# A change to a kernel

A Trainium2 kernel in Tile for eight cores. Each change is traced through the code before it is run; then its result is given, and at the end why.

## The inputs

From the reference program:

~~~python
kernel_name = 'mk_conv_seq_d2_conv_nchw512_3912d8'
~~~

The reference program's inputs, by name, type and shape, before any split over the cores:

~~~text
x: bfloat16 [8, 512, 32, 32]
L0_conv_Wq: bfloat16 [512, 512]
L0_conv_bq: bfloat16 [512]
L0_conv_Wk: bfloat16 [512, 512]
L0_conv_bk: bfloat16 [512]
L0_conv_Wv: bfloat16 [512, 512]
L0_conv_bv: bfloat16 [512]
L0_conv_Wo: bfloat16 [512, 512]
L0_conv_bo: bfloat16 [512]
L0_conv_Wsp: bfloat16 [8, 512]
L0_conv_bsp: bfloat16 [8]
L0_conv_Wse1: bfloat16 [32, 512]
L0_conv_bse1: bfloat16 [32]
L0_conv_Wse2: bfloat16 [512, 32]
L0_conv_bse2: bfloat16 [512]
L0_conv_gamma: bfloat16 [512]
L0_conv_beta: bfloat16 [512]
L1_conv_PE: bfloat16 [32, 32, 32]
L1_conv_Wq: bfloat16 [256, 512]
L1_conv_bq: bfloat16 [256]
L1_conv_Wk: bfloat16 [256, 512]
L1_conv_bk: bfloat16 [256]
L1_conv_Wv: bfloat16 [512, 512]
L1_conv_bv: bfloat16 [512]
L1_conv_W1: bfloat16 [512, 512]
L1_conv_b1: bfloat16 [512]
L1_conv_W2: bfloat16 [512, 512]
L1_conv_b2: bfloat16 [512]
~~~

## The kernel

This version passes the check below.

~~~python
import math
import numpy as np
from concourse import mybir
BF = mybir.dt.bfloat16
F32 = mybir.dt.float32
AF = mybir.ActivationFunctionType
OP = mybir.AluOpType
AX = mybir.AxisListType
NT = 8
CT = 4
H = 8
def input_shard_spec():
    return {"x": (("core_a", "core_b", "hbm"), None, None, None)}
def _pool_tables():
    n = np.arange(1024)
    r, c = n // 32, n % 32
    pm = np.zeros((1024, 49), np.float32)
    up = np.zeros((49, 1024), np.float32)
    for i in range(7):
        r0, r1 = math.floor(i * 32 / 7), math.ceil((i + 1) * 32 / 7)
        for j in range(7):
            c0, c1 = math.floor(j * 32 / 7), math.ceil((j + 1) * 32 / 7)
            pm[(r >= r0) & (r < r1) & (c >= c0) & (c < c1), i * 7 + j] = 1.0
    cell = (r * 7 // 32) * 7 + (c * 7 // 32)
    up[cell, n] = 1.0
    return pm, up
def kernel(tc, ins, outs):
    nc = tc.nc
    out = outs[0]
    pm_np, up_np = _pool_tables()
    import ml_dtypes
    pm_d = nc.inline_tensor(np.ascontiguousarray(pm_np.reshape(8, 128, 49).transpose(1, 0, 2)), name="pm_tab")
    up_d = nc.inline_tensor(up_np.astype(ml_dtypes.bfloat16), name="up_tab")
    id_d = nc.inline_tensor(np.eye(128).astype(ml_dtypes.bfloat16), name="id_tab")
    rep_d = nc.inline_tensor(np.tile(np.eye(32), (1, 4)).astype(ml_dtypes.bfloat16), name="rep_tab")
    from contextlib import ExitStack
    with ExitStack() as es:
        cp = es.enter_context(tc.sbuf_pool(name="const", bufs=1))
        wp = es.enter_context(tc.sbuf_pool(name="work", bufs=1))
        ep = es.enter_context(tc.sbuf_pool(name="epool", bufs=6))
        sp = es.enter_context(tc.sbuf_pool(name="small", bufs=2))
        ps_s = es.enter_context(tc.psum_pool(name="ps_s", bufs=2))
        ps_av = es.enter_context(tc.psum_pool(name="ps_av", bufs=1))
        ps_pj = es.enter_context(tc.psum_pool(name="ps_pj", bufs=2))
        xs = cp.tile([128, CT, 1024], BF, name="xs", tag="tA")
        xin = ins["x"].rearrange("b (t p) h w -> p (b t) (h w)", p=128)
        for t in range(CT):
            (nc.sync if t % 2 == 0 else nc.scalar).dma_start(out=xs[:, t, :], in_=xin[:, t, :])
        ident = cp.tile([128, 128], BF, name="ident")
        nc.scalar.dma_start(out=ident[:], in_=id_d[:, :])
        vecs = [
            ("L0_conv_bq", 4), ("L0_conv_bk", 4), ("L0_conv_bv", 4), ("L0_conv_bse2", 4),
            ("L0_conv_gamma", 4), ("L0_conv_beta", 4), ("L1_conv_b1", 4), ("L1_conv_b2", 4),
            ("L1_conv_bq", 2), ("L1_conv_bk", 2),
        ]
        nrow = sum(k for _, k in vecs)
        vrow = cp.tile([nrow, 128], BF, name="vrow")
        col = {}
        o = 0
        for name, k in vecs:
            nc.gpsimd.dma_start(out=vrow[o:o + k, :], in_=ins[name].rearrange("(k p) -> k p", p=128))
            col[name] = o
            o += k
        wsp = cp.tile([8, 512], BF, name="wsp")
        nc.gpsimd.dma_start(out=wsp[:], in_=ins["L0_conv_Wsp"][:, :])
        wse2 = cp.tile([128, CT, 32], BF, name="wse2")
        nc.gpsimd.dma_start(out=wse2[:], in_=ins["L0_conv_Wse2"].rearrange("(t p) j -> p t j", p=128))
        wse1 = cp.tile([32, 512], BF, name="wse1")
        nc.gpsimd.dma_start(out=wse1[:], in_=ins["L0_conv_Wse1"][:, :])
        bse1 = cp.tile([32, 1], BF, name="bse1")
        nc.gpsimd.dma_start(out=bse1[:], in_=ins["L0_conv_bse1"].rearrange("(p f) -> p f", f=1))
        rows = cp.tile([1, 512 * 3 + 8], BF, name="rows")
        for i, nm in enumerate(["L0_conv_bv", "L0_conv_bo", "L1_conv_bv"]):
            nc.gpsimd.dma_start(out=rows[:, 512 * i:512 * (i + 1)], in_=ins[nm].rearrange("(o f) -> o f", o=1))
        nc.gpsimd.dma_start(out=rows[:, 1536:1544], in_=ins["L0_conv_bsp"].rearrange("(o f) -> o f", o=1))
        pm = cp.tile([128, NT, 49], F32, name="pm")
        nc.gpsimd.dma_start(out=pm[:], in_=pm_d[:, :, :])
        up = cp.tile([49, 1024], BF, name="up")
        nc.gpsimd.dma_start(out=up[:], in_=up_d[:, :])
        rep = cp.tile([32, 128], BF, name="rep")
        nc.gpsimd.dma_start(out=rep[:], in_=rep_d[:, :])
        pe = cp.tile([32, 1024], BF, name="pe")
        nc.gpsimd.dma_start(out=pe[:], in_=ins["L1_conv_PE"].rearrange("d h w -> d (h w)"))
        wT = {}
        for nm in ["L0_conv_Wq", "L0_conv_Wk", "L0_conv_Wv", "L0_conv_Wo", "L1_conv_Wq", "L1_conv_Wk",
                   "L1_conv_Wv", "L1_conv_W1", "L1_conv_W2"]:
            ro = ins[nm].shape[0]
            w = cp.tile([128, CT, ro], BF, name="wT_" + nm)
            nc.sync.dma_start_transpose(out=w[:, :, :], in_=ins[nm][:, :])
            wT[nm] = w
        ones = cp.tile([1, 512], BF, name="ones")
        nc.vector.memset(ones[:], 1.0)
        vt_ps = ps_pj.tile([128, 512], BF, tag="pj")
        nc.tensor.transpose(vt_ps[:, 0:nrow], vrow[:, :], ident[0:nrow, 0:nrow])
        vcol = cp.tile([128, nrow], F32, name="vcol")
        nc.vector.tensor_copy(vcol[:], vt_ps[:, 0:nrow])
        w_ps = ps_pj.tile([128, 512], BF, tag="pj")
        for t in range(CT):
            nc.tensor.transpose(w_ps[:, t * 8:t * 8 + 8], wsp[:, t * 128:(t + 1) * 128], ident[0:8, 0:8])
            nc.tensor.transpose(w_ps[:, 64 + t * 32:64 + (t + 1) * 32], wse1[:, t * 128:(t + 1) * 128], ident[0:32, 0:32])
        wspT = cp.tile([128, CT, 8], BF, name="wspT")
        nc.vector.tensor_copy(wspT[:], w_ps[:, 0:32].rearrange("p (t k) -> p t k", t=CT))
        wse1T = cp.tile([128, CT, 32], BF, name="wse1T")
        nc.vector.tensor_copy(wse1T[:], w_ps[:, 64:192].rearrange("p (t k) -> p t k", t=CT))
        w2_ps = ps_pj.tile([128, 512], BF, tag="pj")
        for t in range(CT):
            nc.tensor.transpose(w2_ps[0:32, t * 128:(t + 1) * 128], wse2[:, t, :], ident[:, :])
        wse2T = cp.tile([32, 512], BF, name="wse2T")
        nc.vector.tensor_copy(wse2T[:], w2_ps[0:32, :])
        psum_x = cp.tile([128, CT], F32, name="psum_x")
        junk = wp.tile([128, 1024], BF, name="junk")
        for t in range(CT):
            if t % 2 == 0:
                nc.vector.tensor_reduce(psum_x[:, t:t + 1], xs[:, t, :], AX.X, OP.add)
            else:
                nc.scalar.activation(junk[:], xs[:, t, :], AF.Copy, accum_out=psum_x[:, t:t + 1])
        pooled = cp.tile([128, CT], BF, name="pooled")
        nc.vector.tensor_scalar(pooled[:], psum_x[:], 1.0 / 1024, None, OP.mult)
        h1_ps = ps_pj.tile([128, 512], F32, tag="pj")
        for t in range(CT):
            nc.tensor.matmul(h1_ps[0:32, 0:1], wse1T[:, t, :], pooled[:, t:t + 1], start=t == 0, stop=t == CT - 1)
        h1 = cp.tile([32, 1], BF, name="h1")
        nc.vector.tensor_scalar(h1[:], h1_ps[0:32, 0:1], bse1[:], 0.0, OP.add, OP.max)
        cw_ps = ps_pj.tile([128, 512], F32, tag="pj")
        for t in range(CT):
            nc.tensor.matmul(cw_ps[:, t:t + 1], wse2T[:, t * 128:(t + 1) * 128], h1[:], start=True, stop=True)
        cw = cp.tile([128, CT], F32, name="cw")
        b = col["L0_conv_bse2"]
        nc.vector.tensor_tensor(cw[:], cw_ps[:, 0:CT], vcol[:, b:b + CT], OP.add)
        nc.scalar.activation(cw[:], cw[:], AF.Tanh, scale=0.5)
        nc.vector.tensor_scalar(cw[:], cw[:], 0.5, 0.5, OP.mult, OP.add)
        xf = cp.tile([128, CT, 1024], BF, name="xf", tag="txf")
        for t in range(CT):
            nc.vector.tensor_scalar(xf[:, t, :], xs[:, t, :], cw[:, t:t + 1], None, OP.mult)
        xmean = cp.tile([128, CT], BF, name="xmean")
        nc.vector.tensor_tensor(xmean[:], pooled[:], cw[:], OP.mult)
        sp_ps = ps_pj.tile([128, 512], F32, tag="pj")
        for n in range(NT):
            for t in range(CT):
                nc.tensor.matmul(sp_ps[:, n * 8:n * 8 + 8], xs[:, t, n * 128:(n + 1) * 128], wspT[:, t, :],
                                 start=(n == 0 and t == 0), stop=False, skip_group_check=True)
            nc.tensor.matmul(sp_ps[:, n * 8:n * 8 + 8], ones[:, 0:128], rows[:, 1536:1544],
                             start=False, stop=True, skip_group_check=True)
        th = cp.tile([128, 64], F32, name="th")
        nc.scalar.activation(th[:], sp_ps[:, 0:64], AF.Tanh, scale=0.5)
        mg_ps = ps_pj.tile([128, 512], F32, tag="pj")
        for n in range(NT):
            nc.tensor.matmul(mg_ps[0:49, 0:8], pm[:, n, :], th[:, n * 8:n * 8 + 8], start=n == 0, stop=n == NT - 1)
        mgb = cp.tile([49, 8], BF, name="mgb")
        nc.vector.tensor_scalar(mgb[:], mg_ps[0:49, 0:8], 0.0, None, OP.is_gt)
        mt_ps = ps_pj.tile([128, 512], F32, tag="pj")
        for n in range(NT):
            nc.tensor.matmul(mt_ps[:, n * 8:n * 8 + 8], up[:, n * 128:(n + 1) * 128], mgb[:], start=True, stop=True)
        mtok = cp.tile([128, NT, H], F32, name="mtok")
        nc.vector.tensor_copy(mtok[:], mt_ps[:, 0:64].rearrange("p (n h) -> p n h", n=NT))
        minv = cp.tile([128, NT, H], F32, name="minv")
        nc.vector.tensor_scalar(minv[:], mtok[:], -1.0, 1.0, OP.mult, OP.add)
        mrow = cp.tile([8, 1024], BF, name="mrow")
        for c in range(2):
            mr_ps = ps_pj.tile([128, 512], F32, tag="pj")
            nc.tensor.matmul(mr_ps[0:8, :], mgb[:], up[:, c * 512:(c + 1) * 512], start=True, stop=True)
            nc.vector.tensor_scalar(mrow[:, c * 512:(c + 1) * 512], mr_ps[0:8, :], -1.0, 1.0, OP.mult, OP.add)
        qk = {}
        qd = {}
        for nm in "qk":
            qk[nm] = cp.tile([128, CT, 1024], BF, name=f"{nm}0", tag=f"t{nm}")
            qd[nm] = cp.tile([128, CT, 1024], BF, name=f"{nm}0d", tag=f"t{nm}d")
        def proj_qk0(t):
            for nm, w, bn in (("q", "L0_conv_Wq", "L0_conv_bq"), ("k", "L0_conv_Wk", "L0_conv_bk")):
                for c in range(2):
                    p = ps_pj.tile([128, 512], F32, tag="pj")
                    for ct in range(CT):
                        nc.tensor.matmul(p[:], wT[w][:, ct, t * 128:(t + 1) * 128], xf[:, ct, c * 512:(c + 1) * 512],
                                         start=ct == 0, stop=ct == CT - 1)
                    bc = col[bn] + t
                    nc.vector.tensor_scalar(qk[nm][:, t, c * 512:(c + 1) * 512], p[:], vcol[:, bc:bc + 1], None, OP.add)
                for j in range(2):
                    nc.sync.dma_start(out=qd[nm][64 * j:64 * j + 64, t, :], in_=qk[nm][64 - 64 * j:128 - 64 * j, t, :])
        v0 = cp.tile([128, NT, H, 66], BF, name="v0", tag="tv")
        def proj_v0(m):
            p = ps_pj.tile([128, 512], F32, tag="pj")
            for ct in range(CT):
                nc.tensor.matmul(p[:], xf[:, ct, m * 128:(m + 1) * 128], wT["L0_conv_Wv"][:, ct, :], start=ct == 0, stop=False)
            nc.tensor.matmul(p[:], ones[:, 0:128], rows[:, 0:512], start=False, stop=True)
            mb = mtok[:, m, :].unsqueeze(2).to_broadcast([128, H, 64])
            nc.vector.tensor_tensor(v0[:, m, :, 0:64], p[:].rearrange("p (h d) -> p h d", h=H), mb, OP.mult)
            nc.vector.tensor_copy(v0[:, m, :, 64:65], mtok[:, m, :].unsqueeze(2))
        proj_qk0(0)
        for m in range(NT):
            proj_v0(m)
        mv = cp.tile([128, CT, 8], BF, name="mv")
        nc.vector.memset(mv[:], 0.0)
        mv_ps = ps_pj.tile([128, 512], F32, tag="pj")
        for t in range(CT):
            for ct in range(CT):
                nc.tensor.matmul(mv_ps[:, t:t + 1], wT["L0_conv_Wv"][:, ct, t * 128:(t + 1) * 128], xmean[:, ct:ct + 1],
                                 start=ct == 0, stop=ct == CT - 1)
        for t in range(CT):
            for j in range(2):
                b = col["L0_conv_bv"] + t
                nc.vector.tensor_tensor(mv[64 * j:64 * j + 64, t, 2 * t + j:2 * t + j + 1], mv_ps[64 * j:64 * j + 64, t:t + 1],
                                        vcol[64 * j:64 * j + 64, b:b + 1], OP.add)
        u_ps = ps_pj.tile([128, 512], F32, tag="pj")
        for ct in range(CT):
            nc.tensor.matmul(u_ps[0:8, :], mv[:, ct, :], wT["L0_conv_Wo"][:, ct, :], start=ct == 0, stop=ct == CT - 1)
        u = cp.tile([8, 512], BF, name="u")
        nc.vector.tensor_copy(u[:], u_ps[0:8, :])
        at = cp.tile([128, NT, 512], BF, name="at", tag="tA")
        for h in range(H):
            t, j = divmod(h, 2)
            r0, r1 = 64 * j, 64 - 64 * j
            av = ps_av.tile([128, 2, 512], F32, tag="av")
            for m in range(NT):
                s = ps_s.tile([128, 1024], F32, tag="s")
                ms = slice(m * 128, (m + 1) * 128)
                nc.tensor.matmul(s[:, 0:512], qk["k"][r0:r0 + 64, t, ms], qk["q"][r0:r0 + 64, t, 0:512], start=True, stop=True)
                nc.tensor.matmul(s[:, 512:1024], qd["k"][r1:r1 + 64, t, ms], qd["q"][r1:r1 + 64, t, 512:1024], start=True, stop=True)
                e = ep.tile([128, 1024], BF, tag="e")
                nc.scalar.activation(e[:], s[:], AF.Exp, scale=0.125)
                for n in range(NT):
                    nc.tensor.matmul(av[:, n // 4, (n % 4) * 65:(n % 4) * 65 + 65], e[:, n * 128:(n + 1) * 128], v0[:, m, h, 0:65],
                                     start=(m == 0 and n % 4 == 0), stop=m == NT - 1, skip_group_check=True)
            avv = av[:, :, 0:260].rearrange("p b (n d) -> p b n d", n=4)
            den = sp.tile([128, NT], F32, tag="den")
            nc.vector.tensor_tensor(den[:].rearrange("p (b n) -> p b n", b=2), avv[:, :, :, 64],
                                    minv[:, :, h].rearrange("p (b n) -> p b n", b=2), OP.add)
            nc.vector.reciprocal(den[:], den[:])
            nc.vector.tensor_tensor(den[:], den[:], mtok[:, :, h], OP.mult)
            nc.vector.tensor_tensor(
                at[:, :, h * 64:(h + 1) * 64].rearrange("p (b n) d -> p b n d", b=2), avv[:, :, :, 0:64],
                den[:].rearrange("p (b n) -> p b n", b=2).unsqueeze(3).to_broadcast([128, 2, 4, 64]), OP.mult)
            if j == 0 and t < 3:
                proj_qk0(t + 1)
        X1 = cp.tile([128, CT, 1024], BF, name="X1")
        atT = cp.tile([128, CT, 1024], BF, name="atT", tag="tk")
        yn = cp.tile([128, NT, 512], BF, name="yn", tag="tq")
        def transpose_block(src, dst, half, ct, evac):
            p = ps_pj.tile([128, 512], BF, tag="pj")
            for n in range(4):
                nc.tensor.transpose(p[:, n * 128:(n + 1) * 128], src[:, half * 4 + n, ct * 128:(ct + 1) * 128], ident[:])
            evac(dst[:, ct, half * 512:(half + 1) * 512], p[:])
        for half in range(2):
            for ct in range(CT):
                transpose_block(at, atT, half, ct,
                                lambda d, p, ct=ct: (nc.vector.tensor_copy(d, p) if ct % 2 else nc.scalar.copy(d, p)))
            for n in range(half * 4, half * 4 + 4):
                ns = slice(n * 128, (n + 1) * 128)
                y = ps_pj.tile([128, 512], F32, tag="pj")
                nc.tensor.matmul(y[:], ones[:, 0:128], rows[:, 512:1024], start=True, stop=False, skip_group_check=True)
                nc.tensor.matmul(y[:], mrow[:, ns], u[:], start=False, stop=False, skip_group_check=True)
                for ct in range(CT):
                    nc.tensor.matmul(y[:, ct * 128:(ct + 1) * 128], xf[:, ct, ns], ident[:], start=False, stop=False, skip_group_check=True)
                for ct in range(CT):
                    nc.tensor.matmul(y[:], atT[:, ct, ns], wT["L0_conv_Wo"][:, ct, :], start=False, stop=ct == CT - 1, skip_group_check=True)
                st = sp.tile([128, 6], F32, tag="st")
                nc.vector.bn_stats(st[:], y[:])
                mvv = sp.tile([128, 2], F32, tag="mvv")
                nc.vector.bn_aggr(mvv[:], st[:])
                rs = sp.tile([128, 1], F32, tag="rs")
                ex = sp.tile([128, 1], F32, tag="ex")
                nc.gpsimd.memset(ex[:], -0.5)
                nc.vector.tensor_scalar(rs[:], mvv[:, 1:2], 1e-5, None, OP.add)
                nc.gpsimd.tensor_tensor(rs[:], rs[:], ex[:], OP.pow)
                nc.vector.tensor_scalar(yn[:, n, :], y[:], mvv[:, 0:1], rs[:], OP.subtract, OP.mult)
            for ct in range(CT):
                g = col["L0_conv_gamma"] + ct
                bt = col["L0_conv_beta"] + ct
                transpose_block(yn, X1, half, ct,
                                lambda d, p, g=g, bt=bt, ct=ct: (
                                    nc.vector.tensor_scalar(d, p, vcol[:, g:g + 1], vcol[:, bt:bt + 1], OP.mult, OP.add)
                                    if ct % 2 else nc.scalar.activation(d, p, AF.Identity, bias=vcol[:, bt:bt + 1], scale=vcol[:, g:g + 1])))
        q1 = {}
        q1d = {}
        for nm in "qk":
            q1[nm] = cp.tile([128, 2, 1024], BF, name=f"{nm}1")
            q1d[nm] = cp.tile([128, 2, 1024], BF, name=f"{nm}1d")
        def proj_qk1(t):
            for nm, w, bn in (("q", "L1_conv_Wq", "L1_conv_bq"), ("k", "L1_conv_Wk", "L1_conv_bk")):
                for c in range(2):
                    cs = slice(c * 512, (c + 1) * 512)
                    p = ps_pj.tile([128, 512], F32, tag="pj")
                    nc.tensor.matmul(p[:], rep[:], pe[:, cs], start=True, stop=False)
                    for ct in range(CT):
                        nc.tensor.matmul(p[:], wT[w][:, ct, t * 128:(t + 1) * 128], X1[:, ct, cs], start=False, stop=ct == CT - 1)
                    bc = col[bn] + t
                    nc.vector.tensor_scalar(q1[nm][:, t, cs], p[:], vcol[:, bc:bc + 1], None, OP.add)
                for j in range(2):
                    nc.sync.dma_start(out=q1d[nm][64 * j:64 * j + 64, t, :], in_=q1[nm][64 - 64 * j:128 - 64 * j, t, :])
        v1 = cp.tile([128, NT, 512], BF, name="v1", tag="txf")
        for t in range(2):
            proj_qk1(t)
        for m in range(NT):
            p = ps_pj.tile([128, 512], F32, tag="pj")
            for ct in range(CT):
                nc.tensor.matmul(p[:], X1[:, ct, m * 128:(m + 1) * 128], wT["L1_conv_Wv"][:, ct, :], start=ct == 0, stop=False)
            nc.tensor.matmul(p[:], ones[:, 0:128], rows[:, 1024:1536], start=False, stop=True)
            nc.vector.tensor_copy(v1[:, m, :], p[:])
        o1 = cp.tile([128, NT, 512], BF, name="o1", tag="tqd")
        sc1 = 1.0 / math.sqrt(32.0)
        for h in range(H):
            t, j = divmod(h, 4)
            r0 = 32 * j
            r1 = (r0 + 64) % 128
            av = ps_av.tile([128, 2, 512], F32, tag="av")
            for m in range(NT):
                s = ps_s.tile([128, 1024], F32, tag="s")
                ms = slice(m * 128, (m + 1) * 128)
                nc.tensor.matmul(s[:, 0:512], q1["k"][r0:r0 + 32, t, ms], q1["q"][r0:r0 + 32, t, 0:512], start=True, stop=True, tile_position=(r0, 0))
                nc.tensor.matmul(s[:, 512:1024], q1d["k"][r1:r1 + 32, t, ms], q1d["q"][r1:r1 + 32, t, 512:1024], start=True, stop=True, tile_position=(r1, 0))
                e = ep.tile([128, 1024], BF, tag="e")
                sm = sp.tile([128, 1], F32, tag="sm", bufs=8)
                nc.scalar.activation(e[:], s[:], AF.Exp, scale=sc1, accum_out=sm[:])
                nc.vector.reciprocal(sm[:], sm[:])
                vn = sp.tile([128, 64], BF, tag="vn", bufs=8)
                nc.vector.tensor_scalar(vn[:], v1[:, m, h * 64:(h + 1) * 64], sm[:], None, OP.mult)
                for n in range(NT):
                    nc.tensor.matmul(av[:, 0, n * 64:(n + 1) * 64], e[:, n * 128:(n + 1) * 128], vn[:],
                                     start=(m == 0 and n == 0), stop=m == NT - 1, skip_group_check=True)
            nc.vector.tensor_copy(o1[:, :, h * 64:(h + 1) * 64], av[:, 0, :].rearrange("p (n d) -> p n d", n=NT))
        oT = cp.tile([128, CT, 1024], BF, name="oT", tag="tkd")
        hm = cp.tile([128, CT, 1024], BF, name="hm", tag="tv")
        fin = cp.tile([128, CT, 1024], BF, name="fin")
        for half in range(2):
            hs = slice(half * 512, (half + 1) * 512)
            for ct in range(CT):
                transpose_block(o1, oT, half, ct,
                                lambda d, p, ct=ct: (nc.vector.tensor_copy(d, p) if ct % 2 else nc.scalar.copy(d, p)))
            for oc in range(CT):
                p = ps_pj.tile([128, 512], F32, tag="pj")
                for ct in range(CT):
                    nc.tensor.matmul(p[:], wT["L1_conv_W1"][:, ct, oc * 128:(oc + 1) * 128], oT[:, ct, hs], start=ct == 0, stop=ct == CT - 1)
                b = col["L1_conv_b1"] + oc
                nc.scalar.activation(hm[:, oc, hs], p[:], AF.Mish, bias=vcol[:, b:b + 1])
            for oc in range(CT):
                p = ps_pj.tile([128, 512], F32, tag="pj")
                for ct in range(CT):
                    nc.tensor.matmul(p[:], wT["L1_conv_W2"][:, ct, oc * 128:(oc + 1) * 128], hm[:, ct, hs], start=ct == 0, stop=ct == CT - 1)
                b = col["L1_conv_b2"] + oc
                nc.vector.scalar_tensor_tensor(fin[:, oc, hs], p[:], vcol[:, b:b + 1], X1[:, oc, hs], OP.add, OP.add)
        for half in range(2):
            hs = slice(half * 512, (half + 1) * 512)
            snd = cp.tile([128, CT * 512], BF, name=f"snd{half}", tag="tk")
            nc.vector.tensor_copy(snd[:].rearrange("p (t n) -> p t n", t=CT), fin[:, :, hs])
            every = cp.tile([128, 8, CT * 512], BF, name=f"every{half}", tag="every")
            with tc.collective(replica_groups=[list(range(8))], shared_outs=[every[:]], sems=1) as cc:
                (recv,) = cc.sems
                inc = cc.remote_dma_broadcast_einops(every[:], snd[:], remote_sem=recv, repeat="R p f -> S p R f")
                cc.wait_inc(recv, inc, acquire=[every[:]])
            for r in range(8):
                (nc.sync if r % 2 else nc.scalar).dma_start(
                    out=out[r].rearrange("(t p) h w -> p t (h w)", p=128)[:, :, hs],
                    in_=every[:, r, :].rearrange("p (t n) -> p t n", t=CT))
~~~

## The check

Each version is built for the chip and then run in the instruction-level simulator with its race detector on. The run must end, and the outputs must be finite and agree with the reference within bounds. A version can fail by a data race, a semaphore race, a deadlock, NaN or inf, wrong values, a read of memory that it has not written, or a refusal by the build. The simulator fills memory that was never written with NaN and refuses most reads of bytes that still belong to an earlier tile. Tile gives a tile its slot at its first write; tiles of one tag take their slots in the order in which the code first writes them, while other ready work may be reordered; a deadlock over slots is found when the kernel is built. The race detector takes semaphore waits and drains, with what follows from them, as order. Queue order serves between TensorE's matmuls and transposes, except in the row-tile case below; on another engine it does not order a compute instruction's write after an earlier compute instruction's read, whatever the distance. It also counts as data races, when nothing orders them, two engines on one PSUM bank and 32-partition quadrant, reads included; two matmuls from different row tiles of one tiling mode into one bank and quadrant; and two Pool instructions in which different Q7 cores both read or both write the same 16 partitions, the cores being counted from each operand's start partition. A wait on an engine's compute instruction covers its earlier compute instructions. Most reads of SBUF or PSUM bytes last written under another tensor's name are refused, padding included.

## Change 1, to the kernel above

~~~diff
--- before.py
+++ after.py
@@ -1,6 +1,7 @@
 import math
 import numpy as np
 from concourse import mybir
+from concourse.libnrt import PhysicalAddress, get_dma_mask_from_physical, logical_to_physical_core_id
 BF = mybir.dt.bfloat16
 F32 = mybir.dt.float32
 AF = mybir.ActivationFunctionType
@@ -24,6 +25,25 @@
     cell = (r * 7 // 32) * 7 + (c * 7 // 32)
     up[cell, n] = 1.0
     return pm, up
+def gather_half(tc, cc, recv, fin, half):
+    nc = tc.nc
+    hs = slice(half * 512, (half + 1) * 512)
+    for arm in tc.SwitchCoreId([mybir.EngineType.Pool], n=256):
+        rank = arm.logical % 8
+        if rank == 0:
+            if half == 0:
+                cc.wait_entry_barrier(synchronizes=[recv[:]])
+            inc = 0
+            for r in range(1, 8):
+                src = logical_to_physical_core_id(arm.logical + r, arm.node_id_4, trn_type="TRN2")
+                inc += bin(get_dma_mask_from_physical(src, arm.pa.phys)).count("1")
+            cc.wait_inc(cc.sems[half], inc, acquire=[recv[:, half]])
+        else:
+            dst = logical_to_physical_core_id(arm.logical - rank, arm.node_id_4, trn_type="TRN2")
+            pa = PhysicalAddress.from_phys(dst, node_id=arm.node_id_4)
+            cc.remote_dma(
+                recv[:, half, rank - 1].rearrange("p t n -> p (t n)"), fin[:, half].rearrange("p t n -> p (t n)"), remote_sem=cc.sems[half], pid=pa.pnc, routing_id=pa.rid,
+                dma_engine_mask=get_dma_mask_from_physical(arm.pa.phys, dst))
 def kernel(tc, ins, outs):
     nc = tc.nc
     out = outs[0]
@@ -37,7 +57,7 @@
     with ExitStack() as es:
         cp = es.enter_context(tc.sbuf_pool(name="const", bufs=1))
         wp = es.enter_context(tc.sbuf_pool(name="work", bufs=1))
-        ep = es.enter_context(tc.sbuf_pool(name="epool", bufs=6))
+        ep = es.enter_context(tc.sbuf_pool(name="epool", bufs=4))
         sp = es.enter_context(tc.sbuf_pool(name="small", bufs=2))
         ps_s = es.enter_context(tc.psum_pool(name="ps_s", bufs=2))
         ps_av = es.enter_context(tc.psum_pool(name="ps_av", bufs=1))
@@ -319,34 +339,28 @@
             nc.vector.tensor_copy(o1[:, :, h * 64:(h + 1) * 64], av[:, 0, :].rearrange("p (n d) -> p n d", n=NT))
         oT = cp.tile([128, CT, 1024], BF, name="oT", tag="tkd")
         hm = cp.tile([128, CT, 1024], BF, name="hm", tag="tv")
-        fin = cp.tile([128, CT, 1024], BF, name="fin")
-        for half in range(2):
-            hs = slice(half * 512, (half + 1) * 512)
-            for ct in range(CT):
-                transpose_block(o1, oT, half, ct,
-                                lambda d, p, ct=ct: (nc.vector.tensor_copy(d, p) if ct % 2 else nc.scalar.copy(d, p)))
-            for oc in range(CT):
-                p = ps_pj.tile([128, 512], F32, tag="pj")
+        fin = cp.tile([128, 2, CT, 512], BF, name="fin")
+        recv = cp.tile([128, 2, 7, CT, 512], BF, name="recv", tag="every")
+        with tc.collective(replica_groups=[list(range(8))], shared_outs=[recv[:]], sems=2) as cc:
+            for half in range(2):
+                hs = slice(half * 512, (half + 1) * 512)
                 for ct in range(CT):
-                    nc.tensor.matmul(p[:], wT["L1_conv_W1"][:, ct, oc * 128:(oc + 1) * 128], oT[:, ct, hs], start=ct == 0, stop=ct == CT - 1)
-                b = col["L1_conv_b1"] + oc
-                nc.scalar.activation(hm[:, oc, hs], p[:], AF.Mish, bias=vcol[:, b:b + 1])
-            for oc in range(CT):
-                p = ps_pj.tile([128, 512], F32, tag="pj")
-                for ct in range(CT):
-                    nc.tensor.matmul(p[:], wT["L1_conv_W2"][:, ct, oc * 128:(oc + 1) * 128], hm[:, ct, hs], start=ct == 0, stop=ct == CT - 1)
-                b = col["L1_conv_b2"] + oc
-                nc.vector.scalar_tensor_tensor(fin[:, oc, hs], p[:], vcol[:, b:b + 1], X1[:, oc, hs], OP.add, OP.add)
-        for half in range(2):
-            hs = slice(half * 512, (half + 1) * 512)
-            snd = cp.tile([128, CT * 512], BF, name=f"snd{half}", tag="tk")
-            nc.vector.tensor_copy(snd[:].rearrange("p (t n) -> p t n", t=CT), fin[:, :, hs])
-            every = cp.tile([128, 8, CT * 512], BF, name=f"every{half}", tag="every")
-            with tc.collective(replica_groups=[list(range(8))], shared_outs=[every[:]], sems=1) as cc:
-                (recv,) = cc.sems
-                inc = cc.remote_dma_broadcast_einops(every[:], snd[:], remote_sem=recv, repeat="R p f -> S p R f")
-                cc.wait_inc(recv, inc, acquire=[every[:]])
-            for r in range(8):
-                (nc.sync if r % 2 else nc.scalar).dma_start(
-                    out=out[r].rearrange("(t p) h w -> p t (h w)", p=128)[:, :, hs],
-                    in_=every[:, r, :].rearrange("p (t n) -> p t n", t=CT))
+                    transpose_block(o1, oT, half, ct,
+                                    lambda d, p, ct=ct: (nc.vector.tensor_copy(d, p) if ct % 2 else nc.scalar.copy(d, p)))
+                for oc in range(CT):
+                    p = ps_pj.tile([128, 512], F32, tag="pj")
+                    for ct in range(CT):
+                        nc.tensor.matmul(p[:], wT["L1_conv_W1"][:, ct, oc * 128:(oc + 1) * 128], oT[:, ct, hs], start=ct == 0, stop=ct == CT - 1)
+                    b = col["L1_conv_b1"] + oc
+                    nc.scalar.activation(hm[:, oc, hs], p[:], AF.Mish, bias=vcol[:, b:b + 1])
+                for oc in range(CT):
+                    p = ps_pj.tile([128, 512], F32, tag="pj")
+                    for ct in range(CT):
+                        nc.tensor.matmul(p[:], wT["L1_conv_W2"][:, ct, oc * 128:(oc + 1) * 128], hm[:, ct, hs], start=ct == 0, stop=ct == CT - 1)
+                    b = col["L1_conv_b2"] + oc
+                    nc.vector.scalar_tensor_tensor(fin[:, half, oc, :], p[:], vcol[:, b:b + 1], X1[:, oc, hs], OP.add, OP.add)
+                gather_half(tc, cc, recv, fin, half)
+                for r in range(8):
+                    (nc.sync if r % 2 else nc.scalar).dma_start(
+                        out=out[r].rearrange("(t p) h w -> p t (h w)", p=128)[:, :, hs],
+                        in_=fin[:, half] if r == 0 else recv[:, half, r - 1, :, :])
~~~

### Trace

1. Hunks in order.
 - Import: adds `PhysicalAddress`, `get_dma_mask_from_physical`, `logical_to_physical_core_id`.
 - New `gather_half`: a Pool switch on the core id. Rank 0 waits on `cc.sems[half]`; ranks 1 to 7 send `fin[:, half]` into `recv[:, half, rank - 1]`.
 - `epool` goes from 6 buffers to 4.
 - The tail: `fin` becomes [128, 2, 4, 512]. `recv` [128, 2, 7, 4, 512] takes tag "every". One collective with `sems=2` replaces two with `sems=1`. `snd` and the broadcast go. The eight output DMAs per half read `fin` for r = 0 and `recv` otherwise.

2. Space. `recv` is 2·7·4·512·2 = 57344 B per partition, where `every` was 32768. `epool` drops 4096, so the net growth is 20480 and a sum is needed.
 - `tA`, `txf`, `tq`, `tqd`, `tk`, `tkd`, `X1`, `fin`: 8·8192 = 65536. `tv` is 8·8·66·2 = 8448. Running total 73984.
 - `wT`: seven of 4096 and two of 2048, 32768: 106752.
 - The four q1/k1 tiles, 4096 each: 123136. `recv`: 180480.
 - `ident` 256, `vrow` 256, `wsp` 1024, `wse2` 256, `wse1` 1024, `bse1` 32, `rows` 3104, `pm` 1568, `up` 2048, `rep` 256, `pe` 2048, `ones` 1024: 12896, giving 193376.
 - `vcol` 160, `wspT` 64, `wse1T` 256, `wse2T` 1024, five tiny tiles (`psum_x`, `pooled`, `h1`, `cw`, `xmean`) 160, `th` 256, `mgb` 32, `mtok` and `minv` 512, `mrow` 2048, `mv` 64, `u` 1024: 5600, giving 198976.
 - `junk` 2048, `epool` 4·2048 = 8192, `small` 5·2·32 + 8·32 + 8·128 = 1600: 210816.
 The Trainium skill's SBUF page gives 224 KiB active less 16 KiB of descriptor scratch, about 208 KiB. The sum leaves about 2,000 B. With six `e` buffers it would be 214912 and not fit, so the cut to 4 is what makes room.

3. Does `epool` with 4 buffers deadlock? Each `e` is written by one Exp, then read by eight matmuls of the same m, and no later `e` is needed to release it. At m = 4 the slot of m = 0 is free once those eight matmuls end. PSUM tag "s" has only two buffers in any case. Closed.

4. `fin` shapes. `fin[:, half, oc, :]` is [128, 512], as are `p[:]` and `X1[:, oc, hs]`. Vector reads one PSUM tensor and one SBUF tensor, plus a scalar pointer in SBUF, all from partition 0. Legal, and only one tensor input comes from PSUM.

5. Semaphore counts, by hand. On rank 0, half 0, `inc` sums the popcount of the mask for the pairs (src, 0), src = 1 to 7. Sender r uses `get_dma_mask_from_physical(arm.pa.phys, dst)`, the same (source, destination) order. Half 0 uses `cc.sems[0]` and half 1 `cc.sems[1]`. Can a fast sender's half 1 fill the wait of half 0? No: the semaphores differ, and each wait needs the whole sum of one half. The unit of increment inside `remote_dma` is left out and is not guessed at.

6. Slots written. For rank 1, half 0 the target is `recv[:, 0, 0]`; for rank 4, `recv[:, 0, 3]`; for rank 7, half 1, `recv[:, 1, 6]`. All fourteen blocks are disjoint, 2048 elements per partition, matching `fin[:, half]`, which is contiguous. In bounds.

7. May a sender overwrite `fin` while its remote DMA still reads? Half 0 reads `fin[:, 0]`, half 1 writes `fin[:, 1]`. Disjoint, and nothing is written after half 1. The removed `snd` copies took their slot waits on "tk" with them; no new user of "tk" follows `atT`.

8. Entry barrier. Rank 0 calls `cc.wait_entry_barrier(synchronizes=[recv[:]])` at half 0 only; the senders print no such call. Whether `remote_dma` waits for the peers' ready signals itself lies in code left out. `recv` is the only tile of its tag, so no earlier tile of that tag occupies rank 0's slot. No printed line makes a cycle here.

9. Output DMAs on rank 0. r = 0 reads `fin[:, half]`, rank 0's own image. r = 1 reads `recv[:, half, 0]`, sent by rank 1; r = 7 reads `recv[:, half, 6]`. The wait carries `acquire=[recv[:, half]]`, so these reads come after the data. Destination `[:, :, hs]` is [128, 4, 512], matching. Rank 0's outputs come out right.

10. Output DMAs on ranks 1 to 7. The loop `for r in range(8)` stands outside `gather_half`, with no test of rank, so each core runs it. Who writes `recv` on rank 3? Every sender's destination is `arm.logical - rank`, the rank 0 core; nobody addresses rank 3. No memset touches `recv`, and the else arm writes only remotely. So on rank 3, `in_=recv[:, half, r - 1, :, :]` for r = 1 to 7 reads bytes with no writer.

11. Did the old code have a writer there? Yes: the pattern `"S p R f"` of `remote_dma_broadcast_einops` filled `every` on all eight cores, followed by a wait on all. That write and wait are gone for seven cores. Listing `recv` in `shared_outs` declares it but moves no data in the printed lines.

12. What follows on rank 3? The untouched bytes hold the simulator's NaN, and the DMA copies them into `out[1]` through `out[7]`. In addition `out[0]` receives rank 3's own `fin`, which is image 3 and not image 0. Does a printed line restrict the compared output to rank 0? Only `input_shard_spec` is printed; no output specification is. How the copies on the eight cores are compared is left out. If only rank 0's copy counted and copies of NaN were let through, the kernel would pass.

13. Weighing. Space, semaphore separation, slot indices and rank 0's path hold. The remaining fault is certain on every schedule: seven cores read `recv` that no one wrote and store NaN into seven images of their output. A refusal of the unwritten read itself is the nearest alternative; since the memory is filled with NaN and the reader is a plain DMA, NaN in the output is the likelier report. The forecast is NaN, with real doubt over whether those copies are examined.

Verdict before the run: it produces NaN or inf (chance of passing: 42 in 100).

### Result

The version read memory that it had not written, or went out of bounds.

~~~text
concourse.bass_interp.WorkerFailure: Worker process crashed during simulation: 7 (exit code 1)
Worker 7 raised RuntimeError: Attempt to read data for sbuf tensor recv_2899 (id: 360) accessed memory that's uninitialized
~~~

## Trying a fix

Step 10 found it: worker 7 is one of the seven cores whose `recv`, in the message `recv_2899`, has no writer, yet the output loop reads it. A repair can confine those reads to rank 0; its arm already holds the wait and keeps the gather one-sided.

~~~diff
--- before.py
+++ after.py
@@ -26,5 +26,5 @@
     up[cell, n] = 1.0
     return pm, up
-def gather_half(tc, cc, recv, fin, half):
+def gather_half(tc, cc, recv, fin, out, half):
     nc = tc.nc
     hs = slice(half * 512, (half + 1) * 512)
@@ -39,4 +39,8 @@
                 inc += bin(get_dma_mask_from_physical(src, arm.pa.phys)).count("1")
             cc.wait_inc(cc.sems[half], inc, acquire=[recv[:, half]])
+            for r in range(8):
+                nc.gpsimd.dma_start(
+                    out=out[r].rearrange("(t p) h w -> p t (h w)", p=128)[:, :, hs],
+                    in_=fin[:, half] if r == 0 else recv[:, half, r - 1, :, :])
         else:
             dst = logical_to_physical_core_id(arm.logical - rank, arm.node_id_4, trn_type="TRN2")
@@ -360,7 +364,3 @@
                     b = col["L1_conv_b2"] + oc
                     nc.vector.scalar_tensor_tensor(fin[:, half, oc, :], p[:], vcol[:, b:b + 1], X1[:, oc, hs], OP.add, OP.add)
-                gather_half(tc, cc, recv, fin, half)
-                for r in range(8):
-                    (nc.sync if r % 2 else nc.scalar).dma_start(
-                        out=out[r].rearrange("(t p) h w -> p t (h w)", p=128)[:, :, hs],
-                        in_=fin[:, half] if r == 0 else recv[:, half, r - 1, :, :])
+                gather_half(tc, cc, recv, fin, out, half)
~~~

Only rank 0's arm now reads `recv`, after its announced count, and the DMAs sit on Pool, the one engine of the switch. No tile grows, so the space total stands. Two risks remain: ranks 1 to 7 leave `out` unwritten, which fails if their copies are compared, and a semaphore increment count in `remote_dma` that the first fault may have hidden. The unused `hs` in `gather_half` suggests that this placement suits the design. Chance of passing: 77 in 100.

The patched version passed the check.

The pass confirms that the reads of `recv` on the seven cores where nobody writes it were the fault and, in the simulator (no chip run was made), that ranks 1 to 7 may leave `out` unwritten. It does not show how their copies are treated. The patch cures the fault and keeps the gather. It gives up issuing the stores alternately from the SP and Activation queues: all sixteen now go out from Pool. Filling `recv` on every core by a broadcast would undo the gather.

## Why change 1 failed

`cc.wait_inc` here executes nothing: by the tools' settled rule it delays this core's later accesses of the acquired buffer, and at the join the other arms are padded to the largest count. A count brings no bytes, so each core that reads `recv` needs something, local or remote, to have written that core's own copy. Before the change the broadcast filled `every` on all eight. The refusal is the stated check's; no text shown says a chip refuses such a read.

The trace in hindsight. The cause was right, but the predicted form of failure was not: NaN was forecast, and the run refused the read. Steps 10 and 11 decided it. Step 12's "the DMA copies them into `out[1]` through `out[7]`" is false for the run, since the read of `recv` was refused. Step 13's "NaN in the output is the likelier report" and its statement that the seven cores "store NaN into seven images of their output" are false for the same reason. Step 12's closing "the kernel would pass" is false too: the read is refused whichever copy of `out` counts.

Step 2's total recounts to 210816 B, leaving about 2,000 B.

The result settles that reads on cores other than rank 0 are examined, whichever `out` is compared. Step 12's doubt over that comparison is settled in part: the patched version passes although ranks 1 to 7 store nothing. Whether rank 3's own `fin` in its `out[0]` would have failed is not settled, because the first run ended at the refused read and the patched version no longer makes that store.

To carry over. When a broadcast to all cores becomes a gather to one, list for each core who writes the receive buffer, and check that no core reads bytes of it that have no writer there. A plain DMA of unwritten SBUF is refused at the read in this simulator, before any NaN reaches an output.
